# A change to a kernel

A Trainium2 kernel in raw Bass. Each change is traced through the code before it is run; then its result is given, and at the end why.

## The inputs

From the reference program:

~~~python
kernel_name = 'mk_xattn_ffn_d4_seqx_r4_4443a2'
~~~

The reference program's inputs, by name, type and shape:

~~~text
x: float32 [4, 512, 512]
ctx_512: float32 [4, 512, 128]
L0_xattn_W_k: float32 [128, 128]
L0_xattn_b_k: float32 [128]
L0_xattn_ln_gamma: float32 [512]
L0_xattn_ln_beta: float32 [512]
L0_ffn_w_gate_up: float32 [4096, 512]
L0_ffn_w_proj: float32 [512, 2048]
L1_xattn_Wq: float32 [512, 512]
L1_xattn_Wkv_expand: float32 [1024, 128]
L1_xattn_Wout: float32 [512, 512]
L1_ffn_Wg: float32 [512, 4]
L1_ffn_bg: float32 [4]
L1_ffn_W1: float32 [4, 512, 2048]
L1_ffn_W2: float32 [4, 2048, 512]
L2_ffn_router_weight: float32 [8, 512]
L2_ffn_gate_up_proj: float32 [8, 704, 512]
L2_ffn_down_proj: float32 [8, 512, 352]
L2_ffn_sh_gate_w: float32 [1408, 512]
L2_ffn_sh_up_w: float32 [1408, 512]
L2_ffn_sh_down_w: float32 [512, 1408]
L2_ffn_shared_gate_w: float32 [1, 512]
L3_ffn_wg: float32 [512, 8]
L3_ffn_w1: float32 [8, 256, 512]
L3_ffn_w2: float32 [8, 512, 256]
~~~

## The kernel

This version passes the check below. Parts that the changes do not touch are left out, as marked.

~~~python
from contextlib import ExitStack, contextmanager
import numpy as np
import concourse.bass as bass
from concourse import mybir
ALU = mybir.AluOpType
ACT = mybir.ActivationFunctionType
AX = mybir.AxisListType
F32 = mybir.dt.float32
F32R = mybir.dt.float32r
BF16 = mybir.dt.bfloat16
I32 = mybir.dt.int32
P = 128
B, S, D = 4, 512, 512
DC = D // P
TB = S // P
NT = B * TB
N = B * S
DMA = 16
EXPERTS1, CAP1 = 4, N // 4
EXPERTS2, TOP2 = 8, 2
BLOCK2 = 256
BLOCKS2 = (N * TOP2 + EXPERTS2 * (BLOCK2 - 1)) // BLOCK2
# ... lines 23 to 27 left out
class Kernel:
    def __init__(self, nc, ctx, dram):
        self.nc, self.dram = nc, dram
# ... lines 31 to 33 left out
        self.ident = self.sb(ctx, "ident", [P, P])
# ... lines 35 to 37 left out
        self.collected = [[ctx.enter_context(nc.semaphore(f"collected{n}_{r}")) for r in range(4)] for n in range(2)]
        self.fetched = [ctx.enter_context(nc.semaphore(f"fetched{c}")) for c in range(len(HID2))]
        self.minus_half = self.sb(ctx, "minus_half", [P, NT])
    def sb(self, ctx, name, shape, dt=F32):
        return ctx.enter_context(self.nc.sbuf_tensor(name, shape, dt))
    def ps(self, ctx, name, shape, dt=F32):
        return ctx.enter_context(self.nc.psum_tensor(name, shape, dt))
    def sems(self, ctx, prefix, names):
        made = [ctx.enter_context(self.nc.semaphore(f"{prefix}_{n}")) for n in names.split()]
        self.used.update(sem.num for sem in made)
        return made
class Room:
    def __init__(self, memory, block, psum):
        self.memory, self.block, self.psum = memory, block, psum
        self.banks = [psum[:, 512 * n:512 * (n + 1)] for n in range(8)]
    def tiles(self, n):
        return self.banks[n].rearrange("p (c q) -> p c q", q=P)
@contextmanager
def stage_room(k, joined=None):
# ... lines 57 to 61 left out
        psum = k.ps(memory, f"psum{k.rooms}", [P, 8 * 512])
# ... lines 63 to 67 left out
        block = block_ctx.enter_context(k.nc.Block())
        @block.gpsimd
        def _(pool):
            pool.sem_clear(range(min(k.used), max(k.used) + 1))
# ... lines 72 to 74 left out
        x_landed, zeroed, made = k.sems(ctx, "load", "x_landed zeroed made")
        block = ctx.enter_context(nc.Block())
        x_rows = k.dram["x"].rearrange("b (t p) d -> p (b t) d", p=P)
        @block.sync
        def _(sp):
            for b in range(B):
                tiles = slice(b * TB, (b + 1) * TB)
                sp.dma_start(k.x[:, tiles, :], x_rows[:, tiles, :]).then_inc(x_landed, DMA)
            sp.wait_ge(x_landed, B * DMA)
# ... lines 84 to 93 left out
class Quantizer:
    OVER_HALF = 0.5 + 2.0 ** -9
    LEAST = 1.0011717677116394e-08
    GROUP = 64
# ... lines 98 to 102 left out
        self.scale, self.result, self.quant = pair("scale", BF16), pair("result", BF16), pair("quant", BF16)
# ... lines 104 to 106 left out
        self.landed = k.sems(ctx, "qz", "landed0 landed1")
        self.grouped, self.split, self.summed, self.scaled, self.step, self.worked, self.done, self.left, self.repeated = k.sems(
            ctx, "qz", "grouped split summed scaled step worked done left repeated")
# ... lines 110 to 112 left out
    def load(self, sp, c, s):
        sp.wait_ge(self.split, 3 * c + 3)
        sp.dma_start(self.raw[s][:, :], dram_row(self.w_in, c)).then_inc(self.landed[s], DMA)
# ... lines 116 to 132 left out
    def quantize(self, dve, c, s):
        mag, scale, step = self.mag[s][:, :], self.scale[s][:, :], self.step
# ... lines 135 to 144 left out
        dve.tensor_tensor(self.result[s][:, :], mag, self.what[:, :], ALU.add).then_inc(self.worked, 1)
    def start_store(self, pool):
# ... lines 147 to 150 left out
        for h in range(2):
            part = slice(self.GROUP * h, self.GROUP * (h + 1))
            pool.memset(self.groups[part, part], 1.0 / self.GROUP).then_inc(self.grouped, 1)
    def store(self, pool, c, s):
        pool.wait_ge(self.worked, c + 1)
        pool.wait_ge(self.left, c + 1)
        pool.tensor_tensor(self.quant[s][:, :], self.result[s][:, :], self.sign[s][:, :], ALU.mult).then_inc(self.done, 1)
# ... lines 158 to 161 left out
        pool.sem_inc(self.left, 1)
    def repeat(self, sp, c, chunks):
# ... lines 164 to 170 stand in the diff
        eps, spread = k.sb(ctx, f"{nm}_eps", [P, TB]), k.sb(ctx, f"{nm}_spread", [P, TB])
        rstd, shift = ([k.sb(ctx, f"{nm}_{n}{s}", [P, TB]) for s in range(2)] for n in ("rstd", "shift"))
        gap = k.sb(ctx, f"{nm}_gap", [P, 2])
        eps_made, measured, aggregated, powered, shifted, ready, turned, high, low = k.sems(
# ... lines 175 to 181 stand in the diff
        def _(pool):
            pool.memset(eps[:, :], 1e-5).then_inc(eps_made, 1)
            pool.sem_inc(powered, 2)
            pool.wait_ge(eps_made, 1)
            def invert(b, s):
                pool.wait_ge(aggregated, TB * b + 2 * TB)
                pool.wait_ge(powered, 2 * b + 2)
                pool.tensor_tensor(spread[:, :], moments[:, :, 1], eps[:, :], ALU.add).then_inc(powered, 1)
                pool.wait_ge(powered, 2 * b + 3)
                pool.wait_ge(ready, TB * b + TB)
                pool.tensor_tensor(rstd[s][:, :], spread[:, :], k.minus_half[:, 0:TB], ALU.pow).then_inc(powered, 1)
            if beside is None:
                with pool.Fori(0, B // 2) as j:
                    for s in range(2):
                        invert(2 * j + s, s)
# ... lines 197 to 203 stand in the diff
        def _(dve):
            dve.sem_inc(aggregated, TB)
            dve.sem_inc(shifted, 1)
            if xT is not None:
                dve.sem_inc(low, TB)
# ... lines 209 to 302 left out
def stage_ffn(k, nm, xT, stream, func, gated, units, unit_rows, unroll, weights_by_block=False, exact=False,
# ... lines 304 to 307 left out
    C = len(unit_rows)
# ... lines 309 to 314 left out
        ctx, block = room.memory, room.block
# ... lines 316 to 342 left out
        def load(sp, landed, dst, free, first, last, q, slot, index):
            for sem in free:
                sp.wait_ge(sem, q + 1)
            to = dst[slot][:, :].bitcast(F32) if exact else dst[slot][:, :]
            sp.dma_start(to, dram_row(stream, index)[:, first:last]).then_inc(landed[slot], DMA)
# ... lines 348 to 352 left out
        def _(sp):
            for sem in w1_free + w2_free:
                sp.sem_inc(sem, CR)
            load_w1(sp, 0, 0, 0)
            load_w1(sp, 1, 1, 1)
            load_w2(sp, 0, 0, 0)
        def split_hi(act, landed, product, raw, hi, made, q, slot, landings, first=False):
# ... lines 360 to 363 left out
        def split_lo(dve, landed, product, raw, hi, lo, hi_made, made, q, slot, landings, first=False):
# ... lines 365 to 381 left out
            def _(act):
                split_w1_hi(act, 0, 0, 1, True)
                split_w1_hi(act, 1, 1, 1, True)
                split_w2_hi(act, 0, 0, 1, True)
            @block.vector
            def _(dve):
                split_w1_lo(dve, 0, 0, 1, True)
                split_w1_lo(dve, 1, 1, 1, True)
                split_w2_lo(dve, 0, 0, 1, True)
# ... lines 391 to 396 left out
            def _(act):
                for free in buffers_free:
                    act.wait_ge(*free)
# ... lines 400 to 572 left out
            def _(pool):
                with pool.Fori(0, B) as b:
                    pool.wait_ge(mean_made, b + 2)
                    pool.tensor_tensor(inv[:, :], inv[:, :], k.minus_half[:, 0:TB], ALU.pow).then_inc(inv_made, 1)
def stage_xattn0(k, xT, w_in, w_out, room, xT_made, probs):
    EPS = 1e-6 * S
    ctx, block = room.memory, room.block
    ctxT = k.sb(ctx, "x0_ctxT", [P, N + S])
# ... lines 581 to 587 left out
    minus_max, total, inv = (k.sb(ctx, f"x0_{n}", [P, TB]) for n in ("minus_max", "total", "inv"))
# ... lines 589 to 593 left out
     aggregated, eps_made, inverse, scaled_made, logits_made, max_made, probs_made, inv_made, x_made) = k.sems(
# ... lines 595 to 599 left out
    LOADS = 6
# ... lines 601 to 733 left out
def stage_attend(k, nm, q_g, k_g, v_g, groups, heads, hd, causal, factor, onto_x=False, beside=None, queries=None):
    H = heads
# ... lines 736 to 740 left out
    USED = 3 * hd
    OW = P // H
    PAIRS = H * TB
    HALF = PAIRS // 2
    RING = 2 * H
    SLOTS = 4
# ... lines 747 to 749 left out
        LAST, VALUES, MAX, RES, Q, K = 1, (5, 9, 13), (8, 11), 7, (3, 15), (12,)
    else:
        LAST, VALUES, MAX, RES, Q, K = 0, (2, 4, 6), (3, 4), 2, (1, 6), (5, 7)
    with stage_room(k) as room:
        ctx, block = room.memory, room.block
        def sb(name, shape, dt=F32):
            return k.sb(ctx, f"{nm}_{name}", shape, dt)
        arr = [sb(f"arr{r}", [P, TB, H, W], F32R) for r in range(SLOTS)]
        arr_k = sb("arr_k", [P, TB, 2, W], F32R)
        qT = [sb(f"qT{r}", [P, 2, S], F32R) for r in range(2)]
        qT_max = [sb(f"qT_max{r}", [P, 2, S], F32R) for r in range(2)]
        kT = [sb(f"kT{r}", [P, 2, S], F32R) for r in range(SLOTS)]
        vals = [sb(f"vals{r}", [P, TB, VH, OW]) for r in range(2)]
        probs = [sb(f"probs{n}", [P, S]) for n in range(RING)]
        resT = sb("resT", [P, S])
        maxima, inv = sb("maxima", [P, TB, H]), sb("inv", [P, TB, H])
        gap = sb("gap", [P, 8])
        result = sb("result", [P, TB, H * hd]) if onto_x else None
        if causal:
            ident16, mask, maskT = sb("ident16", [P, P], BF16), sb("mask", [P, P], BF16), sb("maskT", [P, P], BF16)
        score, scoreT, res, turn = room.banks[0:2], room.banks[2:4], room.banks[4], [room.tiles(n) for n in (5, 6)]
# ... lines 771 to 783 left out
        def is_first(s):
            return isinstance(s, int) and s == 0
# ... lines 786 to 797 left out
        def stack_group(pool, g, ring, first=False):
# ... lines 799 to 857 left out
            def _(act):
                act.wait_ge(cleared, SLOTS + 1)
                for r in range(SLOTS):
                    act.activation(kT[r][:, :, :].rearrange("p h s -> p (h s)"),
                                   arr[r][:, :, :, :].bitcast(F32).rearrange("p t h w -> p (t h w)"), ACT.Copy).then_inc(keys_cleared, 1)
        made = queries(room, beside_norm) if queries is not None else None
# ... lines 864 to 870 left out
            def add(g, batch, piece):
                pool.wait_ge(finished, g + 1)
                take_wait(pool, 4 + batch)
                xt = k.x[:, batch * TB:(batch + 1) * TB, bass.ds(piece * H * hd, H * hd)]
                pool.tensor_tensor(xt, xt, result[:, :, :], ALU.add).then_inc(added, 1)
            def slot(s, ring, ahead, piece):
                if onto_x and not is_first(s):
                    add(s - 1, (ring + 3) % SLOTS, piece)
                if ahead >= 4:
                    stack_group(pool, s + 4, ring)
# ... lines 881 to 897 left out
            def turn_max(ring, n):
                turn_into((n + 1) % 2, lambda t: stack(arr[ring], t, n)).then_inc(turned_max, 1)
            def turn_results():
                turn_into(0, lambda t: resT[:, t * P:(t + 1) * P]).then_inc(turned_res, 1)
# ... lines 902 to 1038 left out
            def move_max(g, ring, n):
                act.wait_ge(turned_max, 2 * g + n + 1)
                act.activation(qT_max[ring % 2][:, n, :], flat((n + 1) % 2), ACT.Copy).then_inc(moved_max, 1)
            def move_res(g):
                act.wait_ge(valued, RING + PAIRS * (g + 1))
                act.wait_ge(turned_res, g + 1)
                act.activation(resT[:, :], res[:, :], ACT.Copy).then_inc(res_moved, 1)
# ... lines 1046 to 1073 left out
        def _(dve):
# ... lines 1075 to 1095 left out
            def keep_values(g, ring):
                dst = vals[ring % 2][:, :, :, 0:hd].rearrange("p t h d -> p (t h) d")
                dve.tensor_copy(dst, per_head(v_g, g)).then_inc(vals_kept, 1)
# ... lines 1099 to 1117 left out
            def slot(s, ring, ahead, piece):
# ... lines 1119 to 1121 left out
                for n in range(PAIRS):
                    if ahead >= 2:
                        max_tile(s + 2, n)
                    if n == RES + 1:
                        if not is_first(s):
                            finish(s - 1)
                            dve.wait_ge(valued, RING + PAIRS * s)
                        if ahead >= 1:
                            keep_values(s + 1, one)
                    if n == min(K[-1] + 1, PAIRS - 1) and ahead >= 3:
# ... lines 1132 to 1137 stand in the diff
        ctx, block = room.memory, room.block
        raw, w_hi, w_lo = k.sb(ctx, f"{nm}_raw", [P, DC, D]), k.sb(ctx, f"{nm}_w_hi", [P, DC, D], F32R), k.sb(ctx, f"{nm}_w_lo", [P, DC, D], F32R)
        fed = [k.sb(ctx, f"{nm}_fed{s}", [P, D]) for s in range(2)]
        hi = [k.sb(ctx, f"{nm}_hi{s}", [P, DC, P], F32R) for s in range(2)]
        lo = [k.sb(ctx, f"{nm}_lo{s}", [P, DC, P], F32R) for s in range(2)]
        gap = k.sb(ctx, f"{nm}_gap", [P, TB])
        turned_ps, out = [room.tiles(s) for s in range(2)], room.banks[2:4]
        landed, w_hi_made, w_lo_made, fed_made, turned, hi_made, lo_made, product, taken = k.sems(
            ctx, nm, "landed w_hi_made w_lo_made fed_made turned hi_made lo_made product taken")
        def place(b, t):
            return of_batch(q_g, b, t)
        @block.sync
        def _(sp):
            sp.dma_start(raw[:, :, :], weights).then_inc(landed, DMA)
        @block.scalar
        def _(act):
            act.wait_ge(landed, DMA)
            act.activation(w_hi[:, :, :], raw[:, :, :], ACT.Copy).then_inc(w_hi_made, 1)
        @block.vector
        def _(dve):
            dve.wait_ge(w_hi_made, 1)
            dve.tensor_tensor(w_lo[:, :, :], raw[:, :, :], w_hi[:, :, :].bitcast(F32), ALU.subtract).then_inc(w_lo_made, 1)
# ... lines 1160 to 1212 left out
        def _(dve):
            dve.sem_inc(lo_made, 2)
            dve.sem_inc(taken, 2)
            def take(b, t):
                dve.wait_ge(product, 2 + TB * b + t + 1)
                o = out[t % 2][:, :]
                if onto_x:
                    xt = row(k.x, b * TB + t)
                    dve.tensor_tensor(xt, xt, o, ALU.add).then_inc(taken, 1)
                else:
                    dve.tensor_copy(place(b, t), o.rearrange("p (n f) -> p n f", n=PIECES)).then_inc(taken, 1)
            def body(b, first):
                for t in range(TB):
# ... lines 1226 to 1231 left out
                    elif not first:
                        take(b - 1, TB - 1)
            body(0, True)
# ... lines 1235 to 1241 stand in the diff
        w_raw, w_hi, w_lo = k.sb(ctx, f"{nm}_raw", [P, 2 * D]), k.sb(ctx, f"{nm}_w_hi", [P, 2 * D], F32R), k.sb(ctx, f"{nm}_w_lo", [P, 2 * D], F32R)
        c_raw = k.sb(ctx, f"{nm}_c", [P, N + S])
        c_hi, c_lo = ([k.sb(ctx, f"{nm}_c_{n}{s}", [P, S], F32R) for s in range(2)] for n in ("hi", "lo"))
# ... lines 1245 to 1250 stand in the diff
            with engine.Fori(0, B // 2) as j:
                for s in range(2):
                    batch(2 * j + s, s)
        @block.sync
        def _(sp):
# ... lines 1256 to 1261 stand in the diff
            def batch(b, s):
                pe.wait_ge(c_lo_made, b + 1)
                for t in range(TB):
                    pe.wait_ge(k_taken, TB * b + t + 1)
                    pe.wait_ge(v_taken, TB * b + t + 1)
                    for h in range(2):
                        for i, (lhs, w) in enumerate(((c_hi, w_hi), (c_hi, w_lo), (c_lo, w_hi))):
                            mm = pe.matmul(out[h][t % 2][:, :], lhs[s][:, t * P:(t + 1) * P], w[:, h * D:(h + 1) * D], start=(i == 0), stop=(i == 2))
                    mm.then_inc(product, 1)
            in_turn(pe, batch)
        @block.scalar
        def _(act):
            act.sem_inc(k_taken, 2)
            act.wait_ge(w_landed, DMA)
# ... lines 1276 to 1291 stand in the diff
            dve.wait_ge(w_hi_made, 1)
            dve.tensor_tensor(w_lo[:, :], w_raw[:, :], w_hi[:, :].bitcast(F32), ALU.subtract).then_inc(w_lo_made, 1)
            def split(b, s):
                dve.wait_ge(c_hi_made, b + 1)
                dve.tensor_tensor(c_lo[s][:, :], c_raw[:, bass.ds(b * S, S)], c_hi[s][:, :].bitcast(F32), ALU.subtract).then_inc(c_lo_made, 1)
            def batch(b, s):
                split(b + 1, 1 - s)
                for t in range(TB):
                    dve.wait_ge(product, 2 * TB + TB * b + t + 1)
                    dve.tensor_copy(place(v_g, b, t), out[1][t % 2][:, :].rearrange("p (n f) -> p n f", n=PIECES)).then_inc(v_taken, 1)
            split(0, 0)
            in_turn(dve, batch)
def stage_route(k, nm, xT, weights, experts, top, probs, choice=None, bias=None, gates=0, straight=False, joined=None,
                xT_made=None, early=None):
    E, R = experts, experts + (1 if gates else 0)
    with stage_room(k, joined) as room:
        ctx, block = room.memory, room.block
# ... lines 1309 to 1313 left out
        shifted, exps, chosen, kept = (k.sb(ctx, f"{nm}_{n}", [P, NT, E]) for n in ("shifted", "exps", "chosen", "kept"))
        top1, total, inv = (k.sb(ctx, f"{nm}_{n}", [P, NT]) for n in ("top1", "total", "inv"))
        columns_ps, turned_ps = room.banks[0][0:R, :], room.tiles(1)
        zeroed, landed, w_hi_made, w_lo_made, product, columns_made, turned, taken, compared, step, exped = k.sems(
            ctx, nm, "zeroed landed w_hi_made w_lo_made product columns_made turned taken compared step exped")
# ... lines 1319 to 1322 left out
        def _(pool):
            pool.memset(columns[:, :], 0.0).then_inc(zeroed, 1)
# ... lines 1325 to 1327 left out
        def _(sp):
            sp.dma_start(raw[:, :, :], weights).then_inc(landed, DMA)
            if bias is not None:
                sp.dma_start(bias_row[:, :], bias.rearrange("(o e) -> o e", o=1).to_broadcast([P, E])).then_inc(bias_landed, DMA)
        @block.scalar
        def _(act):
            act.wait_ge(landed, DMA)
            act.activation(w_hi[:, :, :], raw[:, :, :], ACT.Copy).then_inc(w_hi_made, 1)
        @block.vector
        def _(dve):
            dve.wait_ge(w_hi_made, 1)
            dve.tensor_tensor(w_lo[:, :, :], raw[:, :, :], w_hi[:, :, :].bitcast(F32), ALU.subtract).then_inc(w_lo_made, 1)
# ... lines 1340 to 1421 left out
    picked, part, has, at, none = tiles
# ... lines 1423 to 1445 left out
def stage_capacity(k, nm, probs, choice, top, slots, homes, factors):
    nc = k.nc
    E, CAP = EXPERTS1, CAP1
    LAST = E * CAP
    WAYS, ROUNDS = 7, 10
    with ExitStack() as ctx:
        score = k.sb(ctx, f"{nm}_score", [P, E, NT])
# ... lines 1453 to 1457 left out
        best, room = k.sb(ctx, f"{nm}_best", [P, E]), k.sb(ctx, f"{nm}_room", [P, E])
        above, tied, kept, before, place, fits, ones = (k.sb(ctx, f"{nm}_{n}", [P, E, NT]) for n in (
            "above", "tied", "kept", "before", "place", "fits", "ones"))
        triangle = k.sb(ctx, f"{nm}_triangle", [P, P])
        slot, picked, part = (k.sb(ctx, f"{nm}_{n}", [P, NT, E]) for n in ("slot", "picked", "part"))
        number_i = k.sb(ctx, f"{nm}_number_i", [P, NT], I32)
        number, has, at, none = (k.sb(ctx, f"{nm}_{n}", [P, NT]) for n in ("number", "has", "at", "none"))
        totals = k.ps(ctx, f"{nm}_totals", [P, E, WAYS])
        sums = k.ps(ctx, f"{nm}_sums", [P, 5, E, NT])
        step, made, numbered, bit, counted, summed = k.sems(ctx, nm, "step made numbered bit counted summed")
        block = ctx.enter_context(nc.Block())
# ... lines 1469 to 1471 left out
        def _(pool):
            pool.iota(unit[:, :], pattern=[[1, WAYS]], base=1, channel_multiplier=0).then_inc(numbered, 1)
            pool.iota(three[:, :], pattern=[[0, WAYS]], base=3, channel_multiplier=0).then_inc(numbered, 1)
            pool.iota(high[:, :], pattern=[[0, WAYS]], base=3 * ROUNDS - 3, channel_multiplier=0).then_inc(numbered, 1)
            pool.iota(number_i[:, :], pattern=[[P, NT]], base=LAST + 1, channel_multiplier=1).then_inc(numbered, 1)
            emit_triangle(pool, triangle, made)
# ... lines 1478 to 1560 left out
def stage_spread(k, nm, probs, choice, top, slots, homes, factors, table, joined=None):
    E, C = EXPERTS2, len(HID2)
    LAST = BLOCKS2 * BLOCK2
    SHIFT = BLOCK2.bit_length() - 1
    with stage_room(k, joined) as room:
        ctx, block = room.memory, room.block
        chosen, before, place, ones, slot_e = (k.sb(ctx, f"{nm}_{n}", [P, E, NT]) for n in ("chosen", "before", "place", "ones", "slot_e"))
        triangle = k.sb(ctx, f"{nm}_triangle", [P, P])
        picked, part = (k.sb(ctx, f"{nm}_{n}", [P, NT, E]) for n in ("picked", "part"))
        number_i, block_i, row_i = (k.sb(ctx, f"{nm}_{n}", [P, w], I32) for n, w in (("number_i", NT), ("block_i", BLOCKS2), ("row_i", C)))
        number, has, at, none = (k.sb(ctx, f"{nm}_{n}", [P, NT]) for n in ("number", "has", "at", "none"))
        block_f, row_f = k.sb(ctx, f"{nm}_block_f", [P, BLOCKS2]), k.sb(ctx, f"{nm}_row_f", [P, C])
        needs, through, start = (k.sb(ctx, f"{nm}_{n}", [P, E]) for n in ("needs", "through", "start"))
# ... lines 1574 to 1576 left out
        step, made, numbered, copied, summed = k.sems(ctx, nm, "step made numbered copied summed")
        picks_from = 16
        @block.gpsimd
        def _(pool):
            emit_triangle(pool, triangle, made)
            pool.iota(number_i[:, :], pattern=[[P, NT]], base=LAST + 1, channel_multiplier=1).then_inc(numbered, 1)
            pool.iota(block_i[:, :], pattern=[[1, BLOCKS2]], base=0, channel_multiplier=0).then_inc(numbered, 1)
            pool.iota(row_i[:, :], pattern=[[P, C]], base=-C * P, channel_multiplier=1).then_inc(numbered, 1)
            pool.iota(shift[:, :], pattern=[[0, E]], base=SHIFT, channel_multiplier=0).then_inc(numbered, 1)
        @block.tensor
        def _(pe):
            pe.wait_ge(made, 2)
            pe.wait_ge(step, 1)
            flags = chosen[:, :, :].rearrange("p e t -> p (e t)")
            pe.matmul(sums[:, 0, :, :].rearrange("p e t -> p (e t)"), k.ones[:, :], flags, start=True, stop=True)
            pe.matmul(sums[:, 1, :, :].rearrange("p e t -> p (e t)"), triangle[:, :], flags, start=True, stop=True).then_inc(summed, 1)
# ... lines 1593 to 1640 left out
def emit_dispatch(pool, rows, slots, top, gathered, last, sent, after=()):
    for made in after:
# ... lines 1643 to 1651 left out
        ctx, block = room.memory, room.block
        raw = [k.sb(ctx, f"{nm}_raw{u}", [P, D]) for u in range(U)]
        turned_ps = [room.tiles(u) for u in range(U)]
        landed = k.sems(ctx, nm, " ".join(f"landed{u}" for u in range(U)))
# ... lines 1656 to 1658 left out
        def _(sp):
            sp.wait_ge(*rows_made)
            with sp.Fori(0, NT // U) as j:
                for u in range(U):
                    sp.wait_ge(turned, U * j + u + 1)
                    sp.dma_start(raw[u][:, :], dram_row(tiles, U * j + u)).then_inc(landed[u], DMA)
# ... lines 1665 to 1675 left out
        def _(act):
            with act.Fori(0, NT // U) as j:
                for u in range(U):
                    t = U * j + u
                    act.wait_ge(turned, U + t + 1)
                    act.activation(xT[0][:, :, bass.ds(t * P, P)], turned_ps[u][:, :, :], ACT.Copy).then_inc(high, 1)
# ... lines 1682 to 1751 left out
        def _(pool):
            for b in range(1, BLOCKS2):
                for c in range(C):
                    for s in (w1_hi_made, w1_lo_made, w2_hi_made, w2_lo_made):
                        pool.wait_ge(s, (b - 1) * C + c + 1)
                    emit_fetch(pool, scratch, stream, table, b, c, fetched)
# ... lines 1758 to 1902 left out
def stage_store(k, out):
    with ExitStack() as ctx:
        stored, = k.sems(ctx, "store", "stored")
        block = ctx.enter_context(k.nc.Block())
        @block.sync
        def _(sp):
            out_rows = out.rearrange("b (t p) d -> p (b t) d", p=P)
            for b in range(B):
                tiles = slice(b * TB, (b + 1) * TB)
                sp.dma_start(out_rows[:, tiles, :], k.x[:, tiles, :]).then_inc(stored, DMA)
            sp.wait_ge(stored, B * DMA)
GROUPS = B * 8
HEAD1, HEAD2 = 32, 16
EXPERTS3 = 8
SHARED = 4
def of_batch(t_g, b, t):
    return t_g[:, :, t, :].rearrange("p (n b) f -> p n b f", b=B)[:, :, bass.ds(b, 1), :].rearrange("p n o f -> p (n o) f")
# ... lines 1920 to 1926 stand in the diff
            return [k.sb(ctx, f"{nm}_{part}", [P, DC, N], F32R) for part in ("xT_hi", "xT_lo")]
        early = program.enter_context(ExitStack())
        zeros = k.sb(early, "zeros", [P, D])
        slots_cleared = program.enter_context(nc.semaphore("slots_cleared"))
        def clear_slots(sp):
            for name in ("gathered1", "gathered2"):
                rows = scratch[name].rearrange("(t p) d -> p t d", p=P)
                sp.dma_start(rows, zeros[:, :].rearrange("p (o d) -> p o d", o=1).to_broadcast([P, rows.shape[1], D])).then_inc(slots_cleared, DMA)
            sp.dma_start(scratch["answers1"][N:N + 1, :], zeros[0:1, :]).then_inc(slots_cleared, DMA)
# ... lines 1936 to 1949 left out
        with ExitStack() as ctx:
            q_g, k_g, v_g = (k.sb(ctx, f"a1_{n}", [P, GROUPS, TB, 2 * HEAD1]) for n in ("q", "k", "v"))
# ... lines 1952 to 1958 stand in the diff
        stage_clear(k)
        ctx_g = k.sb(program, "ctx_g", [P, GROUPS, TB, HEAD2])
        fetched = program.enter_context(nc.semaphore("ctx_fetched"))
        def fetch_ctx(sp):
            sp.dma_start(ctx_g[:, :, :, :], dram["ctx_g"]).then_inc(fetched, DMA)
            sp.wait_ge(fetched, DMA)
        homes1, factors1 = k.sb(program, "f1_homes", [P, 2, NT], I32), k.sb(program, "f1_factors", [P, 2, NT])
        with ExitStack() as ctx:
            slots = k.sb(ctx, "f1_slots", [P, 2, NT], I32)
            with ExitStack() as rows_ctx:
                rows = k.sb(rows_ctx, "f1_rows", [P, NT, D])
                probs, choice = (k.sb(rows_ctx, f"f1_{n}", [P, NT, EXPERTS1]) for n in ("probs", "choice"))
# ... lines 1971 to 1979 left out
                with stage_room(k) as room:
                    xT_made = []
                    def turn(start):
                        start()
                        xT_made.extend(stage_turn(k, "tn1", scratch["gathered1"], xT, room, (k.dispatched[0], 2 * NT * DMA)))
                    stage_ffn(k, "ffn1", xT, dram["stream1"], ACT.Gelu, False, 1, [P] * 16, 2, weights_by_block=True, joined=room,
                              between=turn, xT_made=xT_made, store=lambda t: dram_row(answers, t),
# ... lines 1987 to 2014 stand in the diff
                        with ExitStack() as xT_ctx:
# ... lines 2016 to 2062 left out
def pack_stream(halves, w2, rows):
# ... lines 2064 to 2067 left out
    for c in range(len(cuts) - 1):
        n = cuts[c + 1] - cuts[c]
        for i, w in enumerate(halves):
            part = w[cuts[c]:cuts[c + 1]].reshape(n, DC, P).transpose(2, 1, 0)
# ... lines 2072 to 2077 left out
def lay_out(x, ctx_512, L0_xattn_W_k, L0_xattn_b_k, L0_xattn_ln_gamma, L0_xattn_ln_beta, L0_ffn_w_gate_up, L0_ffn_w_proj,
# ... lines 2079 to 2083 left out
    return {
        "x": x,
        "ctxT": np.ascontiguousarray(ctx_512.reshape(N, P).T),
        "wkT": np.ascontiguousarray(L0_xattn_W_k.T), "b_k": L0_xattn_b_k, "gamma": L0_xattn_ln_gamma, "beta": L0_xattn_ln_beta,
        "stream0": pack_stream([L0_ffn_w_gate_up[:width0], L0_ffn_w_gate_up[width0:]], L0_ffn_w_proj.T, [P]),
# ... lines 2089 to 2095 stand in the diff
        "shared2a": pack_stream([L2_ffn_sh_gate_w[:half2], L2_ffn_sh_up_w[:half2]], L2_ffn_sh_down_w.T[:half2], HID2),
        "shared2b": pack_stream([L2_ffn_sh_gate_w[half2:], L2_ffn_sh_up_w[half2:]], L2_ffn_sh_down_w.T[half2:], HID2),
        "router3": by_chunks(L3_ffn_wg),
        "stream3": pack_stream([L3_ffn_w1.reshape(-1, D)], L3_ffn_w2.transpose(0, 2, 1).reshape(-1, D), [P]),
    }
def kernel(**inputs):
# ... lines 2102 to 2105 left out
    dram = {name: nc.dram_tensor(f"in_{name}", a.shape, F32, kind="ExternalInput").ap() for name, a in arrays.items()}
# ... lines 2107 to 2110 left out
~~~

## The check

Each version is built for the chip and then run in the instruction-level simulator with its race detector on. The run must end, and the outputs must be finite and agree with the reference within bounds. A version can fail by a data race, a semaphore race, a deadlock, NaN or inf, wrong values, a read of memory that it has not written, or a refusal by the build. The simulator fills memory that was never written with NaN and refuses most reads of bytes that still belong to an earlier tile. The race detector takes semaphore waits and drains, with what follows from them, as order. Queue order serves between TensorE's matmuls and transposes, except in the row-tile case below; on another engine it does not order a compute instruction's write after an earlier compute instruction's read, whatever the distance. It also counts as data races, when nothing orders them, two engines on one PSUM bank and 32-partition quadrant, reads included; two matmuls from different row tiles of one tiling mode into one bank and quadrant; and two Pool instructions in which different Q7 cores both read or both write the same 16 partitions, the cores being counted from each operand's start partition. A wait on an engine's compute instruction covers its earlier compute instructions. Most reads of SBUF or PSUM bytes last written under another tensor's name are refused, padding included.

## Change 1, to the kernel above

~~~diff
--- before.py
+++ after.py
@@ -164,7 +164,7 @@
         sp.wait_ge(self.left, 2 + chunks)
         sp.dma_start(self.w_out[c:c + 2], self.w_out[0:2]).then_inc(self.repeated, DMA)
         sp.wait_ge(self.repeated, DMA)
-def stage_norm(k, nm, xT=None, tokens=None, rows=None, joined=None, beside=None, before=None):
+def stage_norm(k, nm, xT=None, tokens=None, rows=None, joined=None, beside=None, before=None, bank=0):
     with stage_room(k, joined) as room:
         ctx, block = room.memory, room.block
         stats, moments = k.sb(ctx, f"{nm}_stats", [P, TB, 6]), k.sb(ctx, f"{nm}_moments", [P, TB, 2])
@@ -175,7 +175,7 @@
             ctx, nm, "eps_made measured aggregated powered shifted ready turned high low")
         if xT is not None:
             normed = [k.sb(ctx, f"{nm}_normed{u}", [P, D]) for u in range(TB)]
-            turned_ps = [room.tiles(u) for u in range(TB)]
+            turned_ps = [room.tiles(bank + u) for u in range(TB)]
         copied = k.sems(ctx, nm, " ".join(f"copied{u}" for u in range(TB))) if rows is not None else []
         COPIES = (B + 1) * DMA
         @block.gpsimd
@@ -197,7 +197,7 @@
             else:
                 for b in range(B):
                     invert(b, b % 2)
-                    beside(pool, b, ready, 2 * TB)
+                    beside(pool, b)
             for sem in copied:
                 pool.wait_ge(sem, COPIES)
         @block.vector
@@ -1132,6 +1132,271 @@
                         move_k(s + 3, three)
             all_slots(dve, slot)
             finish(groups - 1)
+def stage_attend_shared(k, nm, ctx_g, q_hi, q_lo, k_hi, k_lo, factor, queries):
+    HD, H, PARTS = HEAD2, 4, 3
+    USED = PARTS * HD
+    HALF = P // 2
+    PAIRS = H * TB
+    SETS = PAIRS // 2
+    RING, SLOTS = 2 * H, 4
+    OW = P // H
+    ROUND = GROUPS // B
+    ROUNDS = (GROUPS - 1 - SLOTS) // ROUND
+    LOADS, PUTS = 2 * PARTS * 2, H
+    LAST, VALUES, MAX, RES = 1, (5, 9, 13), 5, 9
+    with stage_room(k) as room:
+        ctx, block = room.memory, room.block
+        def sb(name, shape, dt=F32):
+            return k.sb(ctx, f"{nm}_{name}", shape, dt)
+        xT = [sb(f"xT_{part}", [P, DC, N], F32R) for part in ("hi", "lo")]
+        qT = [sb(f"qT{r}", [P, 2, S], F32R) for r in range(SLOTS)]
+        kT = [sb(f"kT{r}", [P, S], F32R) for r in range(SLOTS)]
+        vals = [sb(f"vals{r}", [P, TB, OW]) for r in range(2)]
+        probs = [sb(f"probs{n}", [P, S]) for n in range(RING)]
+        resT = sb("resT", [P, S])
+        maxima, inv = sb("maxima", [P, TB, H]), sb("inv", [P, TB, H])
+        split = [sb(f"split{r}", [P, TB, P // 2, 2], F32R) for r in range(2)]
+        maxT = [sb(f"maxT{r}", [2 * H, S]) for r in range(2)]
+        result = sb("result", [P, TB, H * HD])
+        score, scoreT, res, turn = [room.psum[:, 1024 * m:1024 * m + 1024] for m in range(2)], room.banks[4:6], room.banks[6], room.tiles(7)
+        landed, put = ([k.sems(ctx, nm, f"{n}{r}")[0] for r in range(SLOTS)] for n in ("landed", "put"))
+        (cleared, consts, spilled, scored, maxed, max_split, turned_max, max_moved, scoredT, exped, valued, vals_kept, res_moved, turned_res,
+         inv_made, finished, added) = k.sems(
+            ctx, nm, "cleared consts spilled scored maxed max_split turned_max max_moved scoredT exped valued vals_kept res_moved turned_res "
+            "inv_made finished added")
+        def all_slots(engine, slot):
+            slot(0, 0, 0, SLOTS)
+            with engine.Fori(0, ROUNDS) as j:
+                for r in range(ROUND):
+                    slot(ROUND * j + r + 1, r + 1, j, SLOTS)
+            for s in range(ROUND * ROUNDS + 1, GROUPS):
+                slot(s, s - ROUND * ROUNDS, ROUNDS, GROUPS - 1 - s)
+        def is_first(s):
+            return isinstance(s, int) and s == 0
+        def use(place, j):
+            return (ROUND // SLOTS) * j + place // SLOTS
+        def batch_piece(place, j):
+            return j + place // ROUND, place % ROUND
+        def head_tile(n):
+            return n // (PAIRS // 2), 1 - n % 2, n % (PAIRS // 2) // 2
+        def half(par, count):
+            return slice(HALF * par, HALF * par + count)
+        @block.vector
+        def _(dve):
+            for r in range(SLOTS):
+                dve.memset(kT[r][:, :].bitcast(F32), -1.0).then_inc(cleared, 1)
+            for r in range(2):
+                dve.memset(vals[r][:, :, :], 0.0).then_inc(consts, 1)
+                dve.memset(split[r][:, :, :, :].bitcast(F32), 0.0).then_inc(consts, 1)
+            dve.wait_ge(consts, 4)
+            for r in range(2):
+                dve.memset(vals[r][:, :, HD:HD + 1], 1.0).then_inc(consts, 1)
+        made, before = queries(room, xT)
+        def spill(sp, b):
+            sp.wait_ge(made, before + TB * (b + 1))
+            part = slice(b * S, (b + 1) * S)
+            for dst, src in zip((q_hi, q_lo), xT):
+                sp.dma_start(dst.rearrange("(c p) t -> p c t", p=P)[:, :, part], src[:, :, part].bitcast(F32)).then_inc(spilled, DMA)
+        @block.sync
+        def _(sp):
+            sp.wait_ge(cleared, SLOTS)
+            def load(place, j):
+                b, n = batch_piece(place, j)
+                r, tokens = place % SLOTS, bass.ds(b * S, S)
+                for par in range(2):
+                    for i, src in enumerate((q_hi, q_lo, q_hi)):
+                        at = HALF * par + HD * i
+                        rows = src[n * H * HD:(n + 1) * H * HD, tokens].rearrange("(jj par d) t -> par d jj t", jj=2, par=2)
+                        sp.dma_start(qT[r][at:at + HD, :, :].bitcast(F32), rows[par]).then_inc(landed[r], DMA)
+                    for i, src in enumerate((k_hi, k_hi, k_lo)):
+                        at = HALF * par + HD * i
+                        sp.dma_start(kT[r][at:at + HD, :].bitcast(F32), src[n * HD:(n + 1) * HD, tokens]).then_inc(landed[r], DMA)
+            def put_max(place, j, g):
+                r = place % SLOTS
+                sp.wait_ge(max_moved, g + 1)
+                for jj in range(2):
+                    for par in range(2):
+                        at = HALF * par + USED
+                        row0 = 2 * (2 * jj + 1 - par)
+                        sp.dma_start(qT[r][at:at + 2, jj, :].bitcast(F32), maxT[place % 2][row0:row0 + 2, :]).then_inc(put[r], DMA)
+            spill(sp, 0)
+            sp.wait_ge(spilled, 2 * DMA)
+            for g in range(SLOTS - 1):
+                load(g, 0)
+            for b in range(1, B):
+                spill(sp, b)
+            put_max(0, 0, 0)
+            sp.wait_ge(spilled, 2 * B * DMA)
+            def slot(s, place, j, ahead):
+                if ahead >= 3:
+                    if not is_first(s):
+                        sp.wait_ge(scoredT, PAIRS * s)
+                    load(place + 3, j)
+                if ahead >= 1:
+                    put_max(place + 1, j, s + 1)
+            all_slots(sp, slot)
+        @block.tensor
+        def _(pe):
+            pe.sem_inc(valued, RING)
+            pe.sem_inc(turned_res, 1)
+            def scores(g, place, j, n):
+                jj, par, t = head_tile(n)
+                r, m = place % SLOTS, n // 2
+                if n == 0:
+                    pe.wait_ge(landed[r], LOADS * DMA * (use(place, j) + 1))
+                if n % 2 == 0:
+                    pe.wait_ge(maxed, SETS * g + m + 1)
+                mm = pe.matmul(score[m % 2][:, 512 * (n % 2):512 * (n % 2) + S], qT[r][half(par, USED), jj, t * P:(t + 1) * P],
+                               kT[r][half(par, USED), :], start=True, stop=True)
+                if n % 2 == 1:
+                    mm.then_inc(scored, 1)
+            def scores_T(g, place, j, n):
+                t, h, r = n // H, n % H, place % SLOTS
+                if n == 0:
+                    pe.wait_ge(put[r], PUTS * DMA * (use(place, j) + 1))
+                pe.wait_ge(exped, PAIRS * g + n + 1)
+                pe.matmul(scoreT[n % 2][:, :], kT[r][half(h % 2, USED + 2), t * P:(t + 1) * P], qT[r][half(h % 2, USED + 2), h // 2, :],
+                          start=True, stop=True).then_inc(scoredT, 1)
+            def results(g, place, t):
+                if t == 0:
+                    pe.wait_ge(vals_kept, g + 1)
+                    if not is_first(g):
+                        pe.wait_ge(res_moved, g)
+                for h in range(H):
+                    n = t * H + h
+                    pe.wait_ge(exped, 2 + PAIRS * g + n + 1)
+                    pe.matmul(res[h * OW:(h + 1) * OW, :], vals[place % 2][:, t, :], probs[n % RING][:, :],
+                              start=(t == 0), stop=(t == TB - 1), tile_position=(0, h * OW), skip_group_check=True).then_inc(valued, 1)
+            def turn_max(g, place):
+                pe.wait_ge(max_split, 2 * (g + 1))
+                for t in range(TB):
+                    mm = pe.transpose(turn[:, t, :], split[place % 2][:, t, :, :].rearrange("p c o -> p (c o)").bitcast(F32), k.ident[:, :])
+                mm.then_inc(turned_max, 1)
+            def turn_results():
+                for t in range(TB):
+                    mm = pe.transpose(turn[:, t, :], resT[:, t * P:(t + 1) * P], k.ident[:, :])
+                mm.then_inc(turned_res, 1)
+            pe.wait_ge(consts, 6)
+            for g in range(2):
+                for n in range(PAIRS):
+                    scores(g, g, 0, n)
+                    if g == 1 and n == MAX:
+                        pe.wait_ge(made, before + N // P)
+                        turn_max(0, 0)
+            def slot(s, place, j, ahead):
+                first = is_first(s)
+                for n in range(PAIRS):
+                    scores_T(s, place, j, n)
+                    if ahead >= 2:
+                        scores(s + 2, place + 2, j, n)
+                    if n == LAST and not first:
+                        results(s - 1, place + 3, TB - 1)
+                    if n in VALUES:
+                        results(s, place, VALUES.index(n))
+                    if n == MAX and ahead >= 1:
+                        pe.wait_ge(max_moved, s + 1)
+                        if not first:
+                            pe.wait_ge(finished, s)
+                        turn_max(s + 1, place + 1)
+                    if n == RES and not first:
+                        pe.wait_ge(res_moved, s)
+                        if ahead >= 1:
+                            pe.wait_ge(max_moved, s + 2)
+                        else:
+                            pe.wait_ge(finished, s)
+                        turn_results()
+            all_slots(pe, slot)
+            results(GROUPS - 1, GROUPS - 1, TB - 1)
+            pe.wait_ge(res_moved, GROUPS)
+            pe.wait_ge(finished, GROUPS)
+            turn_results()
+        @block.scalar
+        def _(act):
+            act.sem_inc(exped, 2)
+            def move_max(g, place, j):
+                act.wait_ge(turned_max, g + 1)
+                if not (isinstance(g, int) and g < 2):
+                    act.wait_ge(put[(place + 2) % SLOTS], PUTS * DMA * (use(place - 2, j) + 1))
+                act.activation(maxT[place % 2][:, :], turn[0:2 * H, :, :].rearrange("p t q -> p (t q)"), ACT.Copy).then_inc(max_moved, 1)
+            def move_res(g):
+                act.wait_ge(valued, RING + PAIRS * (g + 1))
+                act.wait_ge(turned_res, g + 1)
+                act.activation(resT[:, :], res[:, :], ACT.Copy).then_inc(res_moved, 1)
+            move_max(0, 0, 0)
+            def slot(s, place, j, ahead):
+                for n in range(PAIRS):
+                    act.wait_ge(scoredT, PAIRS * s + n + 1)
+                    act.wait_ge(valued, PAIRS * s + n + 1)
+                    act.activation(probs[n % RING][:, :], scoreT[n % 2][:, :], ACT.Exp, scale=factor).then_inc(exped, 1)
+                    if n == LAST + 1 and not is_first(s):
+                        move_res(s - 1)
+                    if n == MAX + 1 and ahead >= 1:
+                        move_max(s + 1, place + 1, j)
+            all_slots(act, slot)
+            move_res(GROUPS - 1)
+        @block.vector
+        def _(dve):
+            dve.sem_inc(maxed, 2)
+            dve.sem_inc(added, 1)
+            dve.sem_inc(finished, 1)
+            dve.wait_ge(consts, 6)
+            def max_set(g, m):
+                jj, _, t = head_tile(2 * m)
+                dve.wait_ge(scored, SETS * g + m + 1)
+                dve.tensor_reduce(maxima[:, t, 2 * jj:2 * jj + 2], score[m % 2].rearrange("p (h s) -> p h s", h=2), AX.X, ALU.max).then_inc(maxed, 1)
+            def split_maxima(g, place):
+                hi, lo = split[place % 2][:, :, 0:H, 0], split[place % 2][:, :, 0:H, 1]
+                dve.wait_ge(maxed, 2 + SETS * (g + 1))
+                if not (isinstance(g, int) and g < 2):
+                    dve.wait_ge(turned_max, g - 1)
+                dve.tensor_copy(hi, maxima[:, :, :]).then_inc(max_split, 1)
+                dve.wait_ge(max_split, 2 * g + 1)
+                dve.tensor_tensor(lo, maxima[:, :, :], hi.bitcast(F32), ALU.subtract).then_inc(max_split, 1)
+                dve.wait_ge(max_split, 2 * g + 2)
+            def finish(g):
+                dve.wait_ge(turned_res, g + 2)
+                r = turn[:, :, :].rearrange("p t (h o) -> p t h o", h=H)
+                dve.reciprocal(inv[:, :, :], r[:, :, :, HD]).then_inc(inv_made, 1)
+                dve.wait_ge(inv_made, g + 1)
+                dve.wait_ge(added, g + 1)
+                dve.tensor_tensor(result[:, :, :].rearrange("p t (h d) -> p t h d", h=H), r[:, :, :, 0:HD],
+                                  inv[:, :, :].rearrange("p t (h o) -> p t h o", o=1).to_broadcast([P, TB, H, HD]), ALU.mult).then_inc(finished, 1)
+            for m in range(SETS):
+                max_set(0, m)
+            split_maxima(0, 0)
+            for m in range(SETS):
+                max_set(1, m)
+            def slot(s, place, j, ahead):
+                if ahead >= 1:
+                    split_maxima(s + 1, place + 1)
+                for m in range(SETS):
+                    if ahead >= 2:
+                        max_set(s + 2, m)
+                    if m == (RES + 1) // 2 and not is_first(s):
+                        finish(s - 1)
+            all_slots(dve, slot)
+            finish(GROUPS - 1)
+        @block.gpsimd
+        def _(pool):
+            def keep_values(g, place):
+                if not (isinstance(g, int) and g < 2):
+                    pool.wait_ge(valued, RING + PAIRS * (g - 1))
+                src = ctx_g[:, bass.ds(g, 1), :, :].rearrange("p o t d -> p (o t) d")
+                pool.tensor_copy(vals[place % 2][:, :, 0:HD], src).then_inc(vals_kept, 1)
+            def add(g, place, j):
+                b, n = batch_piece(place, j)
+                pool.wait_ge(finished, g + 2)
+                xt = k.x[:, bass.ds(b * TB, TB), n * H * HD:(n + 1) * H * HD]
+                pool.tensor_tensor(xt, xt, result[:, :, :], ALU.add).then_inc(added, 1)
+            pool.wait_ge(consts, 6)
+            keep_values(0, 0)
+            def slot(s, place, j, ahead):
+                if ahead >= 1:
+                    keep_values(s + 1, place + 1)
+                if not is_first(s):
+                    add(s - 1, place - 1, j)
+            all_slots(pool, slot)
+            add(GROUPS - 1, GROUPS - 1 - ROUND * ROUNDS, ROUNDS)
 def stage_project(k, nm, q_g, weights, onto_x, joined=None, rows_made=None, between=None):
     PIECES = q_g.shape[1] // B
     with stage_room(k, joined) as room:
@@ -1235,7 +1500,7 @@
             with dve.Fori(1, B) as b:
                 body(b, False)
             take(B - 1, TB - 1)
-def stage_keys_values(k, nm, ctxT, weights, k_g, v_g, joined=None):
+def stage_keys_values(k, nm, ctxT, weights, k_g, v_g, k_hi, k_lo, joined=None):
     PIECES = k_g.shape[1] // B
     with stage_room(k, joined) as room:
         ctx, block = room.memory, room.block
@@ -1245,6 +1510,7 @@
         out = [room.banks[4:6], room.banks[6:8]]
         w_landed, c_landed, w_hi_made, w_lo_made, c_hi_made, c_lo_made, product, k_taken, v_taken = k.sems(
             ctx, nm, "w_landed c_landed w_hi_made w_lo_made c_hi_made c_lo_made product k_taken v_taken")
+        kept = k.sems(ctx, nm, "kept0 kept1")
         def place(t_g, b, t):
             return of_batch(t_g, b, t)
         def in_turn(engine, batch):
@@ -1256,6 +1522,15 @@
             sp.dma_start(w_raw[:, :], weights).then_inc(w_landed, DMA)
             sp.dma_start(c_raw[:, 0:N], ctxT).then_inc(c_landed, DMA)
             sp.dma_start(c_raw[:, N:N + S], ctxT[:, 0:S]).then_inc(c_landed, DMA)
+            for s in range(2):
+                sp.sem_inc(kept[s], 2 * DMA)
+            def batch(b, s):
+                sp.wait_ge(c_lo_made, b + 1)
+                for dst, src in ((k_hi, c_hi), (k_lo, c_lo)):
+                    sp.dma_start(dst[:, bass.ds(b * S, S)], src[s][:, :].bitcast(F32)).then_inc(kept[s], DMA)
+            in_turn(sp, batch)
+            for s in range(2):
+                sp.wait_ge(kept[s], (B + 2) * DMA)
         @block.tensor
         def _(pe):
             pe.wait_ge(w_lo_made, 1)
@@ -1276,16 +1551,19 @@
             act.activation(w_hi[:, :], w_raw[:, :], ACT.Copy).then_inc(w_hi_made, 1)
             act.wait_ge(c_landed, 2 * DMA)
             act.sem_inc(product, 2 * TB)
-            def split(b, s):
+            def split(b, s, uses):
+                act.wait_ge(kept[s], 2 * DMA * (uses + 1))
                 act.wait_ge(product, TB * b + TB)
                 act.activation(c_hi[s][:, :], c_raw[:, bass.ds(b * S, S)], ACT.Copy).then_inc(c_hi_made, 1)
-            def batch(b, s):
-                split(b + 1, 1 - s)
+            def batch(b, s, j):
+                split(b + 1, 1 - s, j + s)
                 for t in range(TB):
                     act.wait_ge(product, 2 * TB + TB * b + t + 1)
                     act.activation(place(k_g, b, t), out[0][t % 2][:, :].rearrange("p (n f) -> p n f", n=PIECES), ACT.Copy).then_inc(k_taken, 1)
-            split(0, 0)
-            in_turn(act, batch)
+            split(0, 0, 0)
+            with act.Fori(0, B // 2) as j:
+                for s in range(2):
+                    batch(2 * j + s, s, j)
         @block.vector
         def _(dve):
             dve.sem_inc(v_taken, 2)
@@ -1920,7 +2198,7 @@
 def build_program(nc, dram, out):
     scratch = {name: nc.dram_tensor(name, shape, F32, kind="Internal").ap() for name, shape in (
         ("quantized", (D * 4 // P + 2, P, 3 * D)), ("gathered1", (N, D)), ("answers1", (N + 1, D)),
-        ("gathered2", ((BLOCKS2 + 1) * BLOCK2, D)), ("answers2", (BLOCKS2 * BLOCK2, D)))}
+        ("q_hi", (D, N)), ("q_lo", (D, N)), ("k_hi", (P, N)), ("k_lo", (P, N)), ("gathered2", ((BLOCKS2 + 1) * BLOCK2, D)), ("answers2", (BLOCKS2 * BLOCK2, D)))}
     with ExitStack() as program:
         k = Kernel(nc, program, dram)
         def transposed(ctx, nm):
@@ -1952,7 +2230,8 @@
             with stage_room(k) as room:
                 rows_made = stage_norm(k, "n2", tokens=lambda b, t: of_batch(q_g, b, t), joined=room)
                 stage_project(k, "q1", q_g, dram["wq1"], onto_x=False, joined=room, rows_made=rows_made,
-                              between=lambda: stage_keys_values(k, "kv1", dram["ctxT"], dram["wkv1"], k_g, v_g, joined=room))
+                              between=lambda: stage_keys_values(k, "kv1", dram["ctxT"], dram["wkv1"], k_g, v_g, scratch["k_hi"], scratch["k_lo"],
+                                                                        joined=room))
             stage_attend(k, "at1", q_g, k_g, v_g, GROUPS, 2, HEAD1, True, 1.0 / np.sqrt(HEAD1), beside=clear_slots)
             stage_project(k, "o1", q_g, dram["wout1"], onto_x=True)
         early.close()
@@ -1987,28 +2266,25 @@
                               beside=lambda pool: emit_dispatch(pool, rows, slots, 2, scratch["gathered1"], N, k.dispatched[0]))
         stage_clear(k)
         with ExitStack() as ctx:
-            def combine_and_norm(room, beside):
+            def combine_and_norm(room, xT):
                 combiner = Combiner(k, room.memory, "cmb1", scratch["answers1"], homes1, factors1, 2, k.collected[0])
                 @room.block.gpsimd
                 def _(pool):
                     combiner.gather(pool, range(2))
-                def gather_beside(pool, b, made, before):
+                def gather_beside(pool, b):
                     if b + 2 < B:
                         combiner.gather(pool, range(b + 2, b + 3))
-                    beside(pool, b, made, before)
-                return stage_norm(k, "n4", tokens=lambda b, t: of_batch(q_g, b, t), joined=room, beside=gather_beside, before=combiner.add_batch)
+                return stage_norm(k, "n4", xT=xT, joined=room, beside=gather_beside, before=combiner.add_batch, bank=TB)
             for layer in (2, 3):
+                def queries(room, xT):
+                    (low, _), _, _ = combine_and_norm(room, xT) if layer == 2 else stage_norm(k, "n6", xT=xT, joined=room, bank=TB)
+                    return low, TB
+                stage_attend_shared(k, f"at{layer}", ctx_g, scratch["q_hi"], scratch["q_lo"], scratch["k_hi"], scratch["k_lo"],
+                                    1.0 / np.sqrt(HEAD2), queries)
                 with ExitStack() as q_ctx:
-                    flat_q = k.sb(q_ctx, f"a{layer}_q", [P, NT * D])
-                    q_g = flat_q[:, :].rearrange("p (g t f) -> p g t f", g=GROUPS, t=TB)
-                    rows = flat_q[:, :].rearrange("p (t d) -> p t d", t=NT)
-                    def queries(room, beside):
-                        if layer == 2:
-                            return combine_and_norm(room, beside)
-                        return stage_norm(k, f"n{2 * layer}", tokens=lambda b, t: of_batch(q_g, b, t), joined=room, beside=beside)
-                    stage_attend(k, f"at{layer}", q_g, ctx_g, ctx_g, GROUPS, 4, HEAD2, False, 1.0 / np.sqrt(HEAD2), onto_x=True,
-                                 queries=queries)
+                    flat_q = k.sb(q_ctx, f"a{layer}_q", [P, NT * D]) if layer == 2 else None
                     if layer == 2:
+                        rows = flat_q[:, :].rearrange("p (t d) -> p t d", t=NT)
                         slots, homes = (k.sb(q_ctx, f"f2_{n}", [P, TOP2, NT], I32) for n in ("slots", "homes"))
                         factors = k.sb(q_ctx, "f2_factors", [P, TOP2, NT])
                         table = k.sb(q_ctx, "f2_table", [P, BLOCKS2, len(HID2)], I32)
@@ -2089,7 +2365,7 @@
         "wq1": by_chunks(L1_xattn_Wq.T), "wkv1": np.ascontiguousarray(L1_xattn_Wkv_expand.T), "wout1": by_chunks(L1_xattn_Wout.T),
         "router1": by_chunks(L1_ffn_Wg), "bias1": L1_ffn_bg,
         "stream1": pack_stream([L1_ffn_W1.transpose(0, 2, 1).reshape(-1, D)], L1_ffn_W2.reshape(-1, D), [P]),
-        "ctx_g": np.ascontiguousarray(ctx_512.reshape(B, TB, P, 8, HEAD2).transpose(2, 3, 0, 1, 4).reshape(P, GROUPS, TB, HEAD2)),
+        "ctx_g": np.ascontiguousarray(ctx_512.reshape(B, TB, P, 8, HEAD2).transpose(2, 0, 3, 1, 4).reshape(P, GROUPS, TB, HEAD2)),
         "router2": by_chunks(np.concatenate([L2_ffn_router_weight, L2_ffn_shared_gate_w]).T),
         "stream2": pack_stream([gate_up2[:, :width2].reshape(-1, D), gate_up2[:, width2:].reshape(-1, D)],
                                L2_ffn_down_proj.transpose(0, 2, 1).reshape(-1, D), HID2),
~~~

### Trace

1. The hunks in order.
- `stage_norm` gains `bank=0`; the transposes go to `room.tiles(bank + u)`; `beside(pool, b)` loses two arguments.
- `stage_attend_shared` is new: SBUF tensors xT, qT, kT, vals, probs, resT, maxima, inv, split, maxT and result; PSUM banks 0-3 (score), 4-5 (scoreT), 6 (res), 7 (turn); about 25 semaphores.
- `stage_keys_values` stores c_hi and c_lo to DRAM k_hi and k_lo; new `kept0`, `kept1`; ACT's split takes `uses`.
- `build_program` adds scratch q_hi, q_lo, k_hi, k_lo, calls the new stage for layers 2 and 3, and allocates flat_q only for layer 2.
- `ctx_g` is laid out as (P, B, 8, TB, HD).

2. PSUM beside the norm. With bank=4 the norm uses banks 4-7. Before `pe.wait_ge(made, before + N // P)` (4 + 16 = 20) the new PE code only calls `scores`, which writes banks 0-3. `low` starts at TB through `dve.sem_inc(low, TB)`, so 20 means all 16 tiles if each tile adds one; those increments and the return tuple are in left-out lines. turn_max(0), the first write to bank 7, follows that wait, and banks 4-6 follow later in PE order. No overlap shows.

3. `kept`. The start value is 32 on both. ACT trips: split(0,0,0) needs kept[0]>=32; b=0 calls split(1,1,0), needing 32; b=1 calls split(2,0,1), needing 64 = 32 plus both stores of batch 0; b=2 calls split(3,1,1), needing kept[1]>=64; b=3 calls split(4,0,2), needing 96. Stores land twice on each slot, so the end is 32 + 64 = 96 = (B+2)*DMA. Can DVE overwrite c_lo during a store? Its split waits c_hi_made, which ACT raises after the kept wait covering both stores. Two stores share a semaphore, but only full totals are waited on, as the Trainium skill requires of DMA increments. Closed.

4. Layout. Row n*64 + h*16 + d is split as (jj par d), so h = 2jj+par. Group g = 8b + n in batch_piece and in the new ctx_g (transpose 2,0,3,1,4 gives P,B,8,TB,HD). Keys come from ctxT row n*16+d. Rows 0-47 hold (q_hi,q_lo,q_hi) against (k_hi,k_hi,k_lo); rows 48-49 hold the maximum's hi and lo against -1 from the kT memset. Even n has par=1, so maxima column 2jj+(n%2) is 2jj+1-par, and row0 = 2*(2jj+1-par) picks that column's pair in the transpose. Correct.

5. Row tiles into one bank? score bank is 2*(m%2)+n%2 and par=1-n%2, so each bank always takes one row half. scoreT bank n%2 has par h%2 = n%2, again fixed. The four res matmuls sit in column tiles on different quadrants, each with its own start at t=0. No conflict between row tiles.

6. Slots and loop bounds. ROUNDS=(32-1-4)//8=3: slots 0, 1-24, 25-31. `use(place,j)=2j+place//4=g//4`, since 8j is a multiple of 4. LOADS=12 DMAs per slot and PUTS=4 agree with the loops. load(s+3) overwrites slot (s-1)%4 after scoredT>=16s, so group s-1 is finished. At s=28 the last such wait is 448, covering groups up to 27; the puts for 30 and 31 overwrite rows last read by groups 26 and 27. maxT: g=2 waits put[0]>=64; the general count follows group g-2. Closed.

7. Start-up. SP: spill(0), wait 32, loads 0-2, the other spills, put_max(0). PE: scores(0) needs landed[0]=192; scores(1) through n=5; then turn_max(0), needing max_split 2, which DVE gives after eight max sets. ACT move_max(0) raises max_moved to 1, put_max(0) runs, scores_T(0,0) starts. kT's -1 memset precedes every load through `cleared`. No cycle.

8. A middle slot s, for deadlock. exp n needs valued>=16s+n+1; with 8 initial this means pair n-8 is consumed. results at n=5, 9, 13 and next n=1 free four probs each before exp 8, 12, 16 and 20; PE at n needs only exp n-2. move_res(s-1) at n=2 follows results at n=1, and results(s,0) at n=5 waits res_moved>=s. move_max(s+1) after exp 6 needs turn_max(s+1) at PE n=5, itself needing finish(s-2) and move_max(s). turn_results(s-1) at n=9 needs max_moved s+2. DVE does max_set m=5 before finish(s-1); PE reaches n=10-11 after turn_results and needs only set 3. Pool's keep_values(s+1) needs group s-1 consumed, at n=1, then add(s-1). It advances.

9. Same-engine reuse. maxima: the next max_set follows `max_split, 2*g+2`. split: turned_max>=g-1. inv: could reciprocal g overwrite while the multiply of g-1 reads? turned_res>=g+2 follows PE's wait finished>=g+1, which covers finish(g-1); the final pass waits finished 32. result waits `added`. resT waits turned_res. Each has a semaphore path.

10. Last slot. s=31: ahead=0, RES waits finished>=31 (finish(29) done), then turn_results(30); the tail waits res_moved 32 and finished 32. add(31,7,3) gives b=3, n=7. Consistent.

11. First readers and operands. vals columns 17-31 are zeroed, column 16 is 1.0, 0-15 come from Pool after consts 6. split is zeroed beyond column 7 before its transpose. qT rows 50-63 are never read. q and k DRAM rows are read after spilled totals and kept 96. DMAs into F32R tensors go through an F32 view, so no cast; whether the builder asks for a rounded producer cannot be read here. Pool touches only SBUF.

12. Space. xT 64 KiB, qT 16, kT 8, probs 16, split 4, maxT 4 and small tensors make about 116 KiB, and the norm adds 8, while flat_q's 32 KiB and the old arrays go. The Combiner's buffers are left out, so the total cannot be formed.

13. Forecast: the printed counts all close. The riskiest new access is turn_max(0) on bank 7, just used by the norm, closed by `pe.wait_ge(made, before + N // P)`. Residual doubt rests on the hidden norm path with xT plus beside, on space, and on the F32 views. A pass is expected.

Verdict before the run: it passes the check (chance of passing: 73 in 100).

### Result

The version passed the check. It also gave the right result on a Trainium2 chip.

## Why change 1 passed

A near version failed with a data race:

~~~text
PsumBankConflict: PSUM bank conflict (core 0): PE WRITE(psum8) and the earlier DVE READ(psum8) both use PSUM bank 7, partitions 0-31, and nothing orders them: the earlier instruction is DVE instruction #2062 and engine PE is only synchronized with DVE instructions through #2060.
Prior Instruction I-12762 : DVE TensorTensor wait:S[at2_added]>=30 out=[dt.float32@at2_result_set:[[256, 128], [1, 256]]] in=[dt.float32@psum8_set+3584:[[4096, 128], [32, 16], [1, 16]], dt.float32@at2_inv_set:[[16, 128], [1, 16], [0, 16]]] op=AluOpType.mult  update:S[at2_finished]++1
[cut]
~~~

From that version to this one:

~~~diff
--- before.py
+++ after.py
@@ -1303,4 +1303,6 @@
                         if ahead >= 1:
                             pe.wait_ge(max_moved, s + 2)
+                        else:
+                            pe.wait_ge(finished, s)
                         turn_results()
             all_slots(pe, slot)
~~~

The place where it could most easily break is the last slot, s=31, where `ahead` is 0. `turn_results` writes the `turn` tile in bank 7, which DVE's `finish` reads. In slots 1 to 30 PE passes `pe.wait_ge(finished, s)` in the `n == MAX and ahead >= 1` branch before `turn_max`, so the later `turn_results` is covered. At s=31 that branch is skipped. The `else: pe.wait_ge(finished, s)` at `RES` takes its place. `finished` starts at 1 and `finish(g)` brings it to g+2, so the value 31 means that `finish(29)` has ended.

The near version lacks exactly this `else`. Its message names a DVE read of `psum8` with `wait:S[at2_added]>=30`. `finish` waits for g+1, so g=29, and `op=AluOpType.mult` makes it the product in `finish(29)`, instruction #2062, while PE is ordered only through #2060. The PE instruction is cut; it is likely the first transpose of `turn_results()` for group 30. `res_moved` comes from ACT and does not cover that read.

The rule is that two engines on one PSUM bank and quadrant need a semaphore between them, reads included. The PSUM page of the Trainium skill states it, and the message reports a case of it. The chip run of this version gave the right result; no chip run of the near version is shown.

The trace in hindsight. Step 10 decided it: at s=31 "RES waits finished>=31 (finish(29) done)", the wait whose loss the near run reports. Step 9 gives the general path: `turn_results(g)` follows `finished` at g+1, which is `finish(g-1)`, and the tail waits for 32. Step 13 named another access as riskiest, `turn_max(0)` after the norm; that one is closed by `pe.wait_ge(made, before + N // P)`, value 20. Step 2 rested on left-out increments of `low`, step 12 on left-out Combiner buffers, and step 11 left the builder's treatment of F32 views open. The pass settles that the kernel builds with them, that the space suffices and that the checker finds the norm's order sound.

To carry over. Where a wait that guards a shared PSUM bank sits in a branch skipped in a loop's last slots, check that the remaining writes to that bank there have their own wait for the other engine's last read.
